# A change to a kernel

A Trainium2 kernel in raw Bass. Each change is traced through the code before it is run; then its result is given, and at the end why.

## The inputs

From the reference program:

~~~python
kernel_name = 'mk_dlrm_tower_d1_rec_r8_cf98f0'
~~~

The reference program's inputs, by name, type and shape:

~~~text
dense_ctx: float32 [1024, 16]
ids: int32 [1024, 39]
tbl_0: float32 [1250, 32]
tbl_1: float32 [12500, 32]
tbl_2: float32 [1000, 32]
tbl_3: float32 [1250, 32]
tbl_4: float32 [1000, 32]
tbl_5: float32 [1000, 32]
tbl_6: float32 [125000, 32]
tbl_7: float32 [1000, 32]
tbl_8: float32 [1250, 32]
tbl_9: float32 [1000, 32]
tbl_10: float32 [1000, 32]
tbl_11: float32 [1000, 32]
tbl_12: float32 [1250, 32]
tbl_13: float32 [12500, 32]
tbl_14: float32 [1250, 32]
tbl_15: float32 [125000, 32]
tbl_16: float32 [1250, 32]
tbl_17: float32 [12500, 32]
tbl_18: float32 [1250, 32]
tbl_19: float32 [1250, 32]
tbl_20: float32 [125000, 32]
tbl_21: float32 [12500, 32]
tbl_22: float32 [1000, 32]
tbl_23: float32 [125000, 32]
tbl_24: float32 [125000, 32]
tbl_25: float32 [1000, 32]
tbl_26: float32 [1000, 32]
tbl_27: float32 [1000, 32]
tbl_28: float32 [1000, 32]
tbl_29: float32 [1000, 32]
tbl_30: float32 [1000, 32]
tbl_31: float32 [1250, 32]
tbl_32: float32 [1000, 32]
tbl_33: float32 [125000, 32]
tbl_34: float32 [125000, 32]
tbl_35: float32 [12500, 32]
tbl_36: float32 [1000, 32]
tbl_37: float32 [12500, 32]
tbl_38: float32 [1000, 32]
W_top1: float32 [208, 512]
b_top1: float32 [512]
W_top2: float32 [512, 256]
b_top2: float32 [256]
W_top3: float32 [256, 1]
L0_rec_W1: float32 [1521, 128]
L0_rec_W2: float32 [2496, 128]
~~~

## The kernel

This version passes the check below. Parts that the changes do not touch are left out, as marked.

~~~python
from contextlib import ExitStack
import concourse.bass as bass
import numpy as np
from concourse import mybir
B = 1024
NF = 39
D = 32
K1 = 128
HALF = K1 // 2
K2 = 128
DC = 16
T1, T2 = 512, 256
P = 128
TILES = B // P
PAIRS = 4
GT = 512
GB = GT // D
QUAD = P // D
PARTS = 3
COPIES = P // NF
KX = COPIES * NF
HM = (NF + 1) // 2
IN_HALF = (HM, NF - HM)
GI = NF
GR = HALF + GI
GQ = 32
BLOCKS = [(0, 12, 0, 0, 0), (12, 24, 0, GQ, 0), (24, 36, 0, 2 * GQ, 0), (36, NF, 0, 3 * GQ, 0),
          (GQ, NF, GQ, 3 * GQ, NF - 36)]
GSLOTS = 12
NARR = 5
NPROD = 7
CH = 4
CHUNKS = D // CH
# ... lines 34 to 37 left out
I32 = mybir.dt.int32
ARRAYS_OF = [(0, 1), (1, 2), (1, 3), (0, 2), (2, 3), (0, 3), (0, 4)]
LAST_USE = [max(k for k, of in enumerate(ARRAYS_OF) if a in of) for a in range(NARR)]
# ... lines 41 to 48 left out
def looked_up(table_rows):
    fits = [f for f, rows in enumerate(table_rows) if rows_each(rows) and rows_each(rows) <= LOOKUP_PARTS]
    return fits[-LOOKUPS:]
def pieces():
    out = [(a, c * NF, base[a], NF) for a in range(1, 4) for c, base in enumerate(BASE_SETS)]
    return out + [(4, 0, LEFT_STEP, NF), (4, NF, 0, NF)]
def plan_products():
    fields = [[r % NF for r in range(KX)]] + [[None] * KX for _ in range(1, NARR)]
    for a, row, field, rows in pieces():
        fields[a][row:row + rows] = [(field + r) % NF for r in range(rows)]
    pair = [[(i, j) for i, j in zip(fields[a], fields[b]) if j is not None] for a, b in ARRAYS_OF]
    assert len({(min(p), max(p)) for rows in pair for p in rows}) == sum(map(len, pair)) == NF * (NF + 1) // 2
    return pair
ROWS_OF = [len(rows) for rows in plan_products()]
def constants():
    part = {"ident": np.eye(P, dtype=np.float32)}
    for each in range(1, LOOKUP_PARTS + 1):
        part[f"row{each}"] = (np.arange(P)[:, None] * each + np.arange(each)).astype(np.float32)
    part["mask"] = np.repeat((np.arange(P)[:, None] // D == np.arange(QUAD)).astype(np.float32), GI, 1)
    return part
def columns_of(part):
    at, out = 0, {}
    for name, a in part.items():
# ... lines 72 to 102 stand in the diff
    lookups = looked_up(table_rows)
    with ExitStack() as ctx:
        def sb(name, shape, dt=F32):
            return ctx.enter_context(nc.sbuf_tensor(name, shape, dt))
        def bank(name):
            return ctx.enter_context(nc.psum_tensor(name, [P, 512], F32))
        def sem(name):
# ... lines 110 to 119 stand in the diff
        w_top3 = sb("w_top3", [P, T2 // P])
# ... lines 121 to 130 stand in the diff
        x_apart = sb("x_apart", [P, 2, 2 * QUAD, QUAD * GI])
        m_sum = sb("m_sum", [P, HM, P])
        g_sum = sb("g_sum", [P, GSLOTS, P])
        z2 = sb("z2", [P, P])
        z1_odd = sb("z1_odd", [HALF, P])
        z1_dense = sb("z1_dense", [HALF + DC, 2, P])
        h1 = sb("h1", [P, T1 // P, P])
        h2 = sb("h2", [P, T2 // P, P])
        y = sb("y", [1, 2, P])
        room = prod[:, :, :, :].rearrange("p s k n -> p (s k n)")
        places = [rows_each(table_rows[f]) * D for f in lookups]
        width = sum(places)
        def spread(of):
            return [of[0:table_rows[f] // rows_each(table_rows[f]), sum(places[:i]):sum(places[:i + 1])]
                    for i, f in enumerate(lookups)]
        tables = spread(room[:, 0:width])
        tables_rest = spread(room[:, width:2 * width])
        at = 2 * width
        table_parts = []
        for k in range(PARTS):
            table_parts.append(spread(room[:, at:at + width // 2].bitcast(BF16)))
            at += width // 2
        head_ids = room[:, at:at + len(lookups) * P]
# ... lines 154 to 159 stand in the diff
        turned = bank("turned")
        misc = bank("misc")
        gram = ctx.enter_context(nc.psum_tensor("gram", [P, 2, 512], F32))
        def cf(name):
            return const[:, cols[name][0]:cols[name][1]]
        s_ids = sem("s_ids")
        s_const = sem("s_const")
        s_wpair = sem("s_wpair")
        s_wlayer2 = sem("s_wlayer2")
        s_wtop = sem("s_wtop")
        s_dense = [sem("s_dense0"), sem("s_dense1")]
# ... lines 171 to 180 stand in the diff
        table_hi = sem("table_hi")
        table_rest = sem("table_rest")
        table_mid = sem("table_mid")
        table_lo = sem("table_lo")
        one_hot_ready = sem("one_hot_ready")
        lookup_done = sem("lookup_done")
# ... lines 187 to 192 stand in the diff
        h1_done = sem("h1_done")
        h1_ready = sem("h1_ready")
        h2_done = sem("h2_done")
        h2_ready = sem("h2_ready")
# ... lines 197 to 204 stand in the diff
        htt_done = sem("htt_done")
        hx_hidden = sem("hx_hidden")
        xsel_done = sem("xsel_done")
        hx_fields = sem("hx_fields")
        apart_ready = sem("apart_ready")
# ... lines 210 to 219 stand in the diff
            sp.dma_start(ids[:, :, :], ap["ids"].rearrange("(t p) f -> p t f", p=P)).then_inc(s_ids, 16)
            sp.dma_start(head_ids_int[:, :], ap["head_ids"].partition_broadcast(P)).then_inc(s_head_ids, 16)
            sp.dma_start(const[:, :], ap["const"]).then_inc(s_const, 16)
            for i, f in enumerate(lookups):
# ... lines 224 to 233 stand in the diff
            sp.dma_start(w_top2[:, :, :], ap["W_top2"].rearrange("(k p) n -> p k n", p=P)).then_inc(s_wtop, 16)
# ... lines 235 to 344 stand in the diff
                for m in range(GSLOTS):
                    c = m % 2
# ... lines 347 to 381 stand in the diff
                pe.wait_ge(table_lo, i + 1)
                for c in range(each):
                    for k in range(PARTS):
                        last = nc.tensor.matmul(acc[:, i % 2, (i // 2) * D:(i // 2 + 1) * D],
                                                one_hot[i % 2][0:rows, c * P:(c + 1) * P],
                                                table_parts[k][i][:, c * D:(c + 1) * D],
                                                start=(c == 0 and k == 0), stop=(c == each - 1 and k == PARTS - 1))
# ... lines 389 to 524 stand in the diff
                act.wait_ge(table_rest, i + 1)
                nc.scalar.activation(table_parts[1][i], tables_rest[i], copy).then_inc(table_mid, 1)
            act.wait_ge(lookup_done, len(lookups))
# ... lines 528 to 586 stand in the diff
            nc.vector.memset(g_sum[:, :, :], 0.0).then_inc(zeroed, 1)
            nc.vector.memset(h2[:, 0, 0:1], 0.0).then_inc(xt_ready, 1)
            def match_ids(i):
                each = rows_each(table_rows[lookups[i]])
# ... lines 591 to 593 left out
                its = head_ids[0:rows, i * P:(i + 1) * P].rearrange("p (c b) -> p c b", c=1).to_broadcast([rows, each, P])
                row = cf(f"row{each}")[0:rows, :].rearrange("p (c b) -> p c b", b=1).to_broadcast([rows, each, P])
                nc.vector.tensor_tensor(one_hot[i % 2][0:rows, 0:each * P].rearrange("p (c b) -> p c b", c=each),
                                        its, row, ALU.is_equal).then_inc(one_hot_ready, 1)
            dve.wait_ge(s_const, 16)
            dve.wait_ge(head_ids_ready, 1)
            for i in range(len(lookups)):
                dve.wait_ge(table_hi, i + 1)
                nc.vector.tensor_tensor(tables_rest[i], tables[i], table_parts[0][i], ALU.subtract).then_inc(table_rest, 1)
                match_ids(i)
# ... lines 604 to 675 stand in the diff
    def rows(a):
        return np.asarray(a)
    lookups = looked_up([inputs[f"tbl_{f}"].shape[0] for f in range(NF)])
    w1 = rows(inputs["L0_rec_W1"]).reshape(NF, NF, K1)
    w_pair = np.zeros((P, NPROD, HALF), np.float32)
    w_pair_turned = np.zeros((P, NPROD, HALF), np.float32)
    for t, held in enumerate(plan_products()):
        for r, (i, j) in enumerate(held):
            w_pair[r, t] = w1[i, j, :HALF]
            if i != j:
                w_pair_turned[r, t] = w1[j, i, :HALF]
    w2 = rows(inputs["L0_rec_W2"]).reshape(NF, HALF, K2)
    w_layer2 = np.zeros((P, HM, K2), np.float32)
    for i in range(NF):
        par, m = i // HM, i % HM
        w_layer2[par * HALF:(par + 1) * HALF, m] = w2[i]
    w_final1 = np.zeros((P, GSLOTS, HALF), np.float32)
    w_final1_turned = np.zeros((P, GSLOTS, HALF), np.float32)
    for lo, hi, row, part, slot in BLOCKS:
        of = list(range(row, min(row + GQ, NF)))
        for c in range(lo, hi):
            w_final1[part:part + len(of), slot + c - lo] = w1[c, of, HALF:]
            if c >= GQ and row == 0:
                w_final1_turned[part:part + len(of), slot + c - lo] = w1[of, c, HALF:]
    arrays = {
        "ids": rows(inputs["ids"]),
        "head_ids": np.ascontiguousarray(rows(inputs["ids"])[:P, lookups].T).reshape(-1),
        "const": np.concatenate(list(constants().values()), 1),
        "w_pair": w_pair, "w_pair_turned": w_pair_turned, "w_layer2": w_layer2, "w_final1": w_final1,
        "w_final1_turned": w_final1_turned,
# ... lines 706 to 709 left out
        "dense_t": np.ascontiguousarray(rows(inputs["dense_ctx"]).T),
    }
    for f in range(NF):
        arrays[f"tbl_{f}"] = rows(inputs[f"tbl_{f}"])
    nc = bacc.Bacc("TRN2", target_bir_lowering=False, num_devices=1)
    ap = {k: nc.dram_tensor(f"in_{k}", a.shape, mybir.dt.from_np(a.dtype), kind="ExternalInput").ap()
          for k, a in arrays.items()}
# ... lines 717 to 720 left out
~~~

## The check

Each version is built for the chip and then run in the instruction-level simulator with its race detector on. The run must end, and the outputs must be finite and agree with the reference within bounds. A version can fail by a data race, a semaphore race, a deadlock, NaN or inf, wrong values, a read of memory that it has not written, or a refusal by the build. The simulator fills memory that was never written with NaN and refuses most reads of bytes that still belong to an earlier tile.

## Change 1, to the kernel above

~~~diff
--- before.py
+++ after.py
@@ -72,31 +72,6 @@
         out[name] = (at, at + a.shape[1])
         at += a.shape[1]
     return out, at
-class Tile:
-    def __init__(self, eng, reg, mul, add, slot, known, first=False, last=False):
-        self.eng, self.reg, self.mul, self.add, self.known = eng, reg, mul, add, known
-        self.slot, self.first, self.last = slot, first, last
-        self.turn = None if last else PAIRS - 1 if first else PAIRS - 2
-    def linear(self, by, plus):
-        if self.reg is None:
-            return by * self.add + plus
-        key = (by * self.mul, by * self.add + plus)
-        if key not in self.known:
-            self.known[key] = self.eng.snap(self.reg * key[0] + key[1])
-        return self.known[key]
-    def pairs(self, q):
-        return self.linear(PAIRS, q)
-    def starts(self, q, back=1):
-        return self.first and q < back
-    def tiles(self, n):
-        return self.linear(1, n)
-def over_tiles(eng, body):
-    body(Tile(eng, None, 0, 0, 0, {}, first=True))
-    with eng.Fori(0, (TILES - 2) // 2) as it:
-        known = {}
-        body(Tile(eng, it, 2, 1, 1, known))
-        body(Tile(eng, it, 2, 2, 0, known))
-    body(Tile(eng, None, 0, TILES - 1, 1, {}, last=True))
 def build(nc, ap, out):
     cols, ncols = columns_of(constants())
     table_rows = [ap[f"tbl_{f}"].shape[0] for f in range(NF)]
@@ -110,10 +85,8 @@
             return ctx.enter_context(nc.semaphore(name))
         const = sb("const", [P, ncols])
         w_pair = sb("w_pair", [P, NPROD, HALF])
-        w_pair_turned = sb("w_pair_turned", [P, NPROD, HALF])
         w_layer2 = sb("w_layer2", [P, HM, K2])
         w_final1 = sb("w_final1", [P, GSLOTS, HALF])
-        w_final1_turned = sb("w_final1_turned", [P, GSLOTS, HALF])
         w_top1_z2 = sb("w_top1_z2", [P, T1])
         w_top1_z1 = sb("w_top1_z1", [HALF + DC, T1])
         w_top2 = sb("w_top2", [P, T1 // P, T2])
@@ -121,10 +94,9 @@
         b_top1 = sb("b_top1", [P, T1 // P])
         b_top2 = sb("b_top2", [P, T2 // P])
         ids = sb("ids", [P, TILES, NF], I32)
-        ids_now = sb("ids_now", [P, 2, NF], I32)
         x = sb("x", [P, 2, NF, D])
         xt = sb("xt", [KX, 2, P * D])
-        arrays = sb("arrays", [KX, NARR - 1, 2 * GT])
+        arrays = sb("arrays", [KX, 2, NARR - 1, 2 * GT])
         prod = sb("prod", [P, 2, NPROD, 2 * GT])
         hidden_t = sb("hidden_t", [P, GT])
         hx = sb("hx", [P, 2, 2 * QUAD, GR])
@@ -154,6 +126,9 @@
         at += len(lookups) * P
         one_hot = [room[:, at + i * LOOKUP_PARTS * P // 2:at + (i + 1) * LOOKUP_PARTS * P // 2].bitcast(BF16)
                    for i in range(2)]
+        early = arrays[:, :, :, :].rearrange("p s a n -> p (s a n)")
+        w_pair_turned = early[:, 0:NPROD * HALF].rearrange("p (k n) -> p k n", n=HALF)
+        w_final1_turned = early[:, NPROD * HALF:NPROD * HALF + GSLOTS * HALF].rearrange("p (k n) -> p k n", n=HALF)
         head_ids_int = sb("head_ids_int", [P, len(lookups) * P], I32)
         acc = ctx.enter_context(nc.psum_tensor("acc", [P, 2, 512], F32))
         fresh = [bank("fresh0"), bank("fresh1")]
@@ -171,10 +146,9 @@
         gathered = [sem("gathered0"), sem("gathered1")]
         head_gathered = sem("head_gathered")
         zeroed = sem("zeroed")
+        apart_zeroed = sem("apart_zeroed")
         w_ready = sem("w_ready")
         final1_ready = sem("final1_ready")
-        ids_copied = sem("ids_copied")
-        gather_go = sem("gather_go")
         s_head_ids = sem("s_head_ids")
         s_table = [sem(f"s_table{i}") for i in range(len(lookups))]
         head_ids_ready = sem("head_ids_ready")
@@ -187,6 +161,8 @@
         looked_up_kept = sem("looked_up_kept")
         xtr_done = sem("xtr_done")
         xt_ready = sem("xt_ready")
+        xt_copied = sem("xt_copied")
+        first_copied = sem("first_copied")
         z_done = sem("z_done")
         z2_ready = sem("z2_ready")
         z1_ready = sem("z1_ready")
@@ -197,8 +173,7 @@
         y_done = sem("y_done")
         y_ready = sem("y_ready")
         y_out = sem("y_out")
-        xt_copied = [sem(f"xt_copied{q}") for q in range(PAIRS)]
-        array_ready = [None] + [sem(f"array_ready{a}") for a in range(1, NARR)]
+        array_ready = [None] + [[sem(f"array_ready{a}_{s}") for s in range(2)] for a in range(1, NARR)]
         prod_ready = [sem(f"prod_ready{k}") for k in range(NPROD)]
         main_done = sem("main_done")
         hidden_ready = sem("hidden_ready")
@@ -210,10 +185,11 @@
         gram_done = [sem("gram_done_a"), sem("gram_done_b")]
         last_kept = sem("last_kept")
         sums_kept = [sem("sums_kept_a"), sem("sums_kept_b")]
-        def gather_count(n, t):
-            if n.reg is None:
-                return 16 * NF * ((n.add + t + 1) // 2)
-            return n.eng.snap(n.reg * (16 * NF) + 16 * NF * ((n.add + t + 1) // 2))
+        def copied(eng, t, q):
+            if t == q == 0:
+                eng.wait_ge(first_copied, 16 * (COPIES - 1))
+            else:
+                eng.wait_ge(xt_copied, 16 * (COPIES - 1) * (t + 1))
         block = ctx.enter_context(nc.Block())
         @block.sync
         def _(sp):
@@ -224,10 +200,10 @@
                 sp.dma_start(tables[i], ap[f"tbl_{f}"].rearrange("(p c) d -> p (c d)", c=rows_each(table_rows[f])))\
                   .then_inc(s_table[i], 16)
             sp.dma_start(w_pair[:, :, :], ap["w_pair"]).then_inc(s_wpair, 16)
-            sp.dma_start(w_pair_turned[:, :, :], ap["w_pair_turned"]).then_inc(s_wpair, 16)
+            sp.dma_start(w_pair_turned, ap["w_pair_turned"][0:KX]).then_inc(s_wpair, 16)
             sp.dma_start(w_layer2[:, :, :], ap["w_layer2"]).then_inc(s_wlayer2, 16)
             sp.dma_start(w_final1[:, :, :], ap["w_final1"]).then_inc(s_wlayer2, 16)
-            sp.dma_start(w_final1_turned[:, :, :], ap["w_final1_turned"]).then_inc(s_wlayer2, 16)
+            sp.dma_start(w_final1_turned, ap["w_final1_turned"][0:KX]).then_inc(s_wlayer2, 16)
             sp.dma_start(w_top1_z1[0:HALF, :], ap["W_top1"][0:HALF, :]).then_inc(s_wtop, 16)
             sp.dma_start(w_top1_z2[:, :], ap["W_top1"][HALF:HALF + K2, :]).then_inc(s_wtop, 16)
             sp.dma_start(w_top1_z1[HALF:, :], ap["W_top1"][HALF + K2:, :]).then_inc(s_wtop, 16)
@@ -235,110 +211,92 @@
             sp.dma_start(w_top3[:, :], ap["W_top3"]).then_inc(s_wtop, 16)
             sp.dma_start(b_top1[:, :], ap["b_top1"]).then_inc(s_wtop, 16)
             sp.dma_start(b_top2[:, :], ap["b_top2"]).then_inc(s_wtop, 16)
-            both = 16 * (COPIES - 1)
-            def copy_fields(n, q):
-                tokens = slice(q * 2 * GT, (q + 1) * 2 * GT)
+            def build_arrays(t, q):
+                quarter = PAIRS * t + q
+                if q == 0 or quarter == 1:
+                    copied(sp, t, q)
+                if quarter == 0:
+                    sp.wait_ge(w_ready, 1)
+                    sp.wait_ge(final1_ready, 1)
+                for a, row, field, rows in pieces():
+                    if quarter >= 2:
+                        sp.wait_ge(prod_ready[LAST_USE[a]], quarter - 1)
+                    sp.dma_start(arrays[row:row + rows, quarter % 2, a - 1, :],
+                                 xt[field:field + rows, t % 2, q * 2 * GT:(q + 1) * 2 * GT])\
+                      .then_inc(array_ready[a][quarter % 2], 16)
+            def copy_fields(t, lo, hi, done):
+                sp.wait_ge(xt_ready, CHUNKS * (t + 1) + 1)
                 for c in range(1, COPIES):
-                    sp.dma_start(xt[c * NF:(c + 1) * NF, n.slot, tokens], xt[0:NF, n.slot, tokens])\
-                      .then_inc(xt_copied[q], 16)
-            def build_arrays(n, q, ahead=True):
-                for i, (a, row, field, rows) in enumerate(pieces()):
-                    if i == 1 and q + 1 < PAIRS and ahead:
-                        sp.wait_ge(xt_copied[q + 1], n.linear(both, both))
-                    elif not n.starts(q):
-                        sp.wait_ge(prod_ready[LAST_USE[a]], n.pairs(q))
-                    sp.dma_start(arrays[row:row + rows, a - 1, :],
-                                 xt[field:field + rows, n.slot, q * 2 * GT:(q + 1) * 2 * GT]).then_inc(array_ready[a], 16)
-            def tile(n):
-                sp.wait_ge(xt_ready, n.linear(CHUNKS, CHUNKS + 1))
-                copy_fields(n, 0)
-                sp.wait_ge(xt_copied[0], n.linear(both, both))
-                if n.first:
-                    build_arrays(n, 0, ahead=False)
-                    copy_fields(n, 1)
-                    sp.wait_ge(xt_copied[1], both)
-                else:
-                    copy_fields(n, 1)
-                    build_arrays(n, 0)
-                copy_fields(n, 2)
-                copy_fields(n, 3)
-                for q in range(1, PAIRS):
-                    build_arrays(n, q)
-            over_tiles(sp, tile)
+                    sp.dma_start(xt[c * NF:(c + 1) * NF, t % 2, lo:hi], xt[0:NF, t % 2, lo:hi]).then_inc(done, 16)
+            copy_fields(0, 0, 2 * GT, first_copied)
+            copy_fields(0, 2 * GT, P * D, xt_copied)
+            for t in range(TILES):
+                for q in range(PAIRS):
+                    build_arrays(t, q)
+                    if q == 2 and t + 1 < TILES:
+                        copy_fields(t + 1, 0, P * D, xt_copied)
             sp.wait_ge(y_out, 16 * TILES)
         @block.gpsimd
         def _(pool):
             pool.wait_ge(s_ids, 16)
-            def tile(n):
-                if not n.first:
-                    pool.wait_ge(xt_ready, n.linear(CHUNKS, 1 - CHUNKS))
-                pool.tensor_copy(ids_now[:, n.slot, :], ids[:, bass.ds(n.tiles(0), 1), :].rearrange("p a f -> p (a f)"))\
-                    .then_inc(ids_copied, 1)
-                pool.wait_ge(ids_copied, n.tiles(1))
-                pool.sem_inc(gather_go, 1)
+            for t in range(TILES):
+                if t >= 2:
+                    pool.wait_ge(xt_ready, CHUNKS * (t - 1) + 1)
                 for f in range(NF):
-                    if n.first and f in lookups:
+                    if t == 0 and f in lookups:
                         continue
-                    done = gathered[n.slot]
-                    if n.first:
+                    done = gathered[t % 2]
+                    if t == 0:
                         done = head_gathered
                     pool.indirect_dma_start(
-                        out=x[:, n.slot, f, :], out_offset=None, in_=ap[f"tbl_{f}"],
-                        in_offset=bass.IndirectOffsetOnAxis(ap=ids_now[:, n.slot, f:f + 1], axis=0),
+                        out=x[:, t % 2, f, :], out_offset=None, in_=ap[f"tbl_{f}"],
+                        in_offset=bass.IndirectOffsetOnAxis(ap=ids[:, t, f:f + 1], axis=0),
                     ).then_inc(done, 16)
-            over_tiles(pool, tile)
         @block.tensor
         def _(pe):
-            def transposes(n, t, c):
-                if n.reg is not None:
-                    nc.tensor.transpose(fresh[c % 2][:, 0:P], x[:, (n.slot + t) % 2, 0:P // D, :].rearrange("p f d -> p (f d)"),
-                                        cf("ident"))
+            def transposes(t, c):
                 for i in range(CH):
-                    last = nc.tensor.transpose(fresh[c % 2][0:NF, i * P:(i + 1) * P], x[:, (n.slot + t) % 2, :, c * CH + i],
-                                               cf("ident"))
+                    last = nc.tensor.transpose(fresh[c % 2][0:NF, i * P:(i + 1) * P], x[:, t % 2, :, c * CH + i], cf("ident"))
                 last.then_inc(xtr_done, 1)
-            def hidden(n, q, k):
-                if k == 0 and not n.starts(q, back=2):
-                    pe.wait_ge(hidden_ready, n.pairs(q - 1))
-                pe.wait_ge(prod_ready[k], n.pairs(q + 1))
+            def hidden(quarter, k):
+                if k == 0 and quarter >= 2:
+                    pe.wait_ge(hidden_ready, quarter - 1)
+                pe.wait_ge(prod_ready[k], quarter + 1)
                 rows = ROWS_OF[k]
                 for g in range(2):
-                    last = nc.tensor.matmul(acc[g * HALF:(g + 1) * HALF, q % 2, :], w_pair[0:rows, k, :],
-                                            prod[0:rows, q % 2, k, g * GT:(g + 1) * GT],
+                    last = nc.tensor.matmul(acc[g * HALF:(g + 1) * HALF, quarter % 2, :], w_pair[0:rows, k, :],
+                                            prod[0:rows, quarter % 2, k, g * GT:(g + 1) * GT],
                                             start=(k == 0), stop=(k == NPROD - 1))
                 if k == NPROD - 1:
                     last.then_inc(main_done, 1)
-            def turn_hidden(n, q):
-                if not n.starts(q):
-                    pe.wait_ge(hx_fields, n.pairs(q + 1))
-                pe.wait_ge(hidden_ready, n.pairs(q + 1))
+            def turn_hidden(quarter):
+                if quarter + 1 < PAIRS * TILES or quarter >= 1:
+                    pe.wait_ge(hx_fields, quarter + 1)
+                pe.wait_ge(hidden_ready, quarter + 1)
                 for u in range(QUAD):
                     last = nc.tensor.transpose(turned[:, u * P:(u + 1) * P], hidden_t[:, u * P:(u + 1) * P], cf("ident"))
                 last.then_inc(htt_done, 1)
-            def turn_fields(n, q):
+            def turn_fields(t, q):
+                if PAIRS * t + q >= 1:
+                    pe.wait_ge(hx_hidden, PAIRS * t + q)
                 for u in range(2 * QUAD):
                     at = q * 2 * GT + (u % 2) * GT + (u // 2) * P
-                    last = nc.tensor.transpose(turned[:, u * GI:(u + 1) * GI], xt[0:NF, n.slot, at:at + P],
+                    last = nc.tensor.transpose(turned[:, u * GI:(u + 1) * GI], xt[0:NF, t % 2, at:at + P],
                                                cf("ident")[0:NF, 0:NF])
                 last.then_inc(xsel_done, 1)
-            def gram_sums(n, q, g, at_end=False):
-                pe.wait_ge(hx_hidden, n.pairs(q + 1))
-                pe.wait_ge(hx_fields, n.pairs(q + 1))
-                pe.wait_ge(apart_ready, n.pairs(q + 1))
-                sums = gram
-                if at_end and g == 0:
-                    sums = acc
-                elif at_end:
-                    pe.wait_ge(sums_kept[1], n.pairs(q))
-                elif g == 1 or not n.starts(q):
-                    pe.wait_ge(sums_kept[1 - g], n.pairs(q + g))
+            def gram_sums(quarter, g, sums=gram):
+                pe.wait_ge(hx_hidden, quarter + 1)
+                pe.wait_ge(hx_fields, quarter + 1)
+                pe.wait_ge(apart_ready, quarter + 1)
+                if sums is gram and (g == 1 or quarter >= 1):
+                    pe.wait_ge(sums_kept[1 - g], quarter + g)
                 for u in range(QUAD):
                     last = nc.tensor.matmul(sums[0:GR, u // 2, (u % 2) * QUAD * GI:(u % 2 + 1) * QUAD * GI],
-                                            hx[:, q % 2, 2 * u + g, :], x_apart[:, q % 2, 2 * u + g, :],
+                                            hx[:, quarter % 2, 2 * u + g, :], x_apart[:, quarter % 2, 2 * u + g, :],
                                             start=True, stop=True)
                 last.then_inc(gram_done[g], 1)
-            def layer2(n):
-                pe.wait_ge(sums_kept[1], n.pairs(0))
+            def layer2(t):
+                pe.wait_ge(sums_kept[1], PAIRS * (t + 1))
                 for m in range(HM):
                     nc.tensor.matmul(misc[:, 0:P], w_layer2[:, m, :], m_sum[:, m, :],
                                      start=(m == 0), stop=(m == HM - 1))
@@ -347,35 +305,30 @@
                     last = nc.tensor.matmul(misc[c * HALF:(c + 1) * HALF, P:2 * P], w_final1[:, m, :],
                                             g_sum[:, m, :], start=(m < 2), stop=(m >= GSLOTS - 2))
                 last.then_inc(z_done, 1)
-            def tower1(n):
-                slot = 1 - n.slot
-                pe.wait_ge(z2_ready, n.tiles(0))
-                pe.wait_ge(s_dense[slot], dense_loads(n))
+            def tower1(t):
+                pe.wait_ge(z2_ready, t + 1)
+                pe.wait_ge(s_dense[t % 2], 16 * (t // 2 + 1))
                 for c in range(T1 // P):
                     nc.tensor.matmul(misc[:, c * P:(c + 1) * P], w_top1_z2[:, c * P:(c + 1) * P], z2[:, :],
                                      start=True, stop=False)
                     if c == 0:
-                        pe.wait_ge(z1_ready, n.tiles(0))
+                        pe.wait_ge(z1_ready, t + 1)
                     last = nc.tensor.matmul(misc[:, c * P:(c + 1) * P], w_top1_z1[:, c * P:(c + 1) * P],
-                                            z1_dense[:, slot, :], start=False, stop=True)
+                                            z1_dense[:, t % 2, :], start=False, stop=True)
                 last.then_inc(h1_done, 1)
-            def tower2(n):
-                pe.wait_ge(h1_ready, n.tiles(0))
+            def tower2(t):
+                pe.wait_ge(h1_ready, t + 1)
                 for c in range(T2 // P):
                     for k in range(T1 // P):
                         last = nc.tensor.matmul(misc[:, c * P:(c + 1) * P], w_top2[:, k, c * P:(c + 1) * P], h1[:, k, :],
                                                 start=(k == 0), stop=(k == T1 // P - 1))
                 last.then_inc(h2_done, 1)
-            def tower3(n):
-                pe.wait_ge(h2_ready, n.tiles(0))
+            def tower3(t):
+                pe.wait_ge(h2_ready, t + 1)
                 for k in range(T2 // P):
                     last = nc.tensor.matmul(misc[0:1, 0:P], w_top3[:, k:k + 1], h2[:, k, :],
                                             start=(k == 0), stop=(k == T2 // P - 1))
                 last.then_inc(y_done, 1)
-            def dense_loads(n):
-                if n.reg is None:
-                    return 16 * ((n.add - 1) // 2 + 1)
-                return n.eng.snap(n.reg * 16 + 16 * ((n.add - 1) // 2 + 1))
             for i, f in enumerate(lookups):
                 rows, each = tables[i].shape[0], rows_each(table_rows[f])
                 pe.wait_ge(one_hot_ready, i + 1)
@@ -389,136 +342,141 @@
                 last.then_inc(lookup_done, 1)
             for _ in range(WARM_UP):
                 nc.tensor.matmul(fresh[0][:, 0:ncols], cf("ident"), const[:, :], start=True, stop=True)
-            first = Tile(pe, None, 0, 0, 0, {}, first=True)
             pe.wait_ge(looked_up_kept, len(lookups))
             pe.wait_ge(head_gathered, 16 * (NF - len(lookups)))
             for c in range(CHUNKS):
                 if c >= 2:
                     pe.wait_ge(xt_ready, c)
-                transposes(first, 0, c)
+                transposes(0, c)
             pe.wait_ge(w_ready, 1)
             pe.wait_ge(s_wlayer2, 3 * 16)
             pe.wait_ge(final1_ready, 1)
             pe.wait_ge(s_wtop, 7 * 16)
-            def pair(n, q):
-                tower = not n.first
-                def chunk(c):
-                    if n.turn and q == (n.turn if c >= CHUNKS // 2 else n.turn - 1):
-                        if c == 0:
-                            pe.wait_ge(gathered[1 - n.slot], gather_count(n, 1))
-                        pe.wait_ge(xt_ready, n.linear(CHUNKS, CHUNKS + c))
-                        transposes(n, 1, c)
-                chunk(4)
-                if not n.starts(q, back=2):
-                    gram_sums(n, q - 2, 1)
-                chunk(5)
-                if not n.starts(q):
-                    turn_hidden(n, q - 1)
-                hidden(n, q, 0)
-                chunk(6)
-                hidden(n, q, 1)
-                chunk(7)
-                if tower and q == 3:
-                    tower2(n)
-                hidden(n, q, 2)
-                if tower and q == 1:
-                    layer2(n)
-                if not n.starts(q):
-                    gram_sums(n, q - 1, 0)
-                turn_fields(n, q)
-                chunk(0)
-                hidden(n, q, 3)
-                chunk(1)
-                hidden(n, q, 4)
-                chunk(2)
-                hidden(n, q, 5)
-                if tower and q == 1:
-                    tower1(n)
-                if tower and q == 3:
-                    tower3(n)
-                chunk(3)
-                hidden(n, q, 6)
-            def tile(n):
+            def next_fields(t, c):
+                if c == 0:
+                    pe.wait_ge(gathered[(t + 1) % 2], 16 * NF * ((t + 1 + 1) // 2))
+                pe.wait_ge(xt_ready, CHUNKS * (t + 1) + c)
+                transposes(t + 1, c)
+            def quarter_of(t, q):
+                now = PAIRS * t + q
+                turn = t + 1 < TILES and q in (1, 2)
+                c = (q - 1) * CHUNKS // 2
+                if now >= 2:
+                    gram_sums(now - 2, 1)
+                if turn:
+                    next_fields(t, c)
+                    next_fields(t, c + 1)
+                hidden(now, 0)
+                hidden(now, 1)
+                if now >= 1:
+                    turn_hidden(now - 1)
+                if turn:
+                    next_fields(t, c + 2)
+                if t >= 1 and q == 3:
+                    tower2(t - 1)
+                hidden(now, 2)
+                hidden(now, 3)
+                if t >= 1 and q == 1:
+                    layer2(t - 1)
+                if t >= 1 and q == 2:
+                    tower1(t - 1)
+                if now >= 1:
+                    gram_sums(now - 1, 0)
+                turn_fields(t, q)
+                if turn:
+                    next_fields(t, c + 3)
+                hidden(now, 4)
+                hidden(now, 5)
+                hidden(now, 6)
+                if t >= 1 and q == 3:
+                    tower3(t - 1)
+            for t in range(TILES):
                 for q in range(PAIRS):
-                    pair(n, q)
-            over_tiles(pe, tile)
-            end = Tile(pe, None, 0, TILES, 0, {})
-            gram_sums(end, -2, 1)
-            turn_hidden(end, -1)
-            gram_sums(end, -1, 0, at_end=True)
+                    quarter_of(t, q)
+            end = PAIRS * TILES
+            gram_sums(end - 2, 1)
+            turn_hidden(end - 1)
+            gram_sums(end - 1, 0, acc)
             pe.wait_ge(last_kept, 1)
-            gram_sums(end, -1, 1, at_end=True)
+            gram_sums(end - 1, 1)
             pe.wait_ge(last_kept, 3)
-            layer2(end)
-            pe.wait_ge(z2_ready, end.tiles(0))
-            tower1(end)
-            tower2(end)
-            tower3(end)
+            layer2(TILES - 1)
+            tower1(TILES - 1)
+            tower2(TILES - 1)
+            tower3(TILES - 1)
         @block.scalar
         def _(act):
             copy = ACT.Copy
             act.wait_ge(s_head_ids, 16)
             nc.scalar.activation(head_ids, head_ids_int[:, :], copy).then_inc(head_ids_ready, 1)
-            def keep_transposes(n, t, c):
-                slot = (n.slot + t) % 2
-                act.wait_ge(xtr_done, n.linear(CHUNKS, CHUNKS * t + c + 1))
-                if c == 0 and not n.first:
-                    act.wait_ge(prod_ready[NPROD - 1], n.pairs(0))
-                    act.wait_ge(xsel_done, n.pairs(0))
-                at = xt[0:NF, slot, :].rearrange("p (b d) -> p b d", d=D)[:, :, c * CH:(c + 1) * CH]
+            def keep_transposes(t, c):
+                act.wait_ge(xtr_done, CHUNKS * t + c + 1)
+                if c == 0 and t >= 2:
+                    act.wait_ge(prod_ready[NPROD - 1], PAIRS * (t - 1))
+                    act.wait_ge(xsel_done, PAIRS * (t - 1))
+                at = xt[0:NF, t % 2, :].rearrange("p (b d) -> p b d", d=D)[:, :, c * CH:(c + 1) * CH]
                 nc.scalar.activation(at, fresh[c % 2][0:NF, :].rearrange("p (d b) -> p b d", d=CH), copy).then_inc(xt_ready, 1)
-            def keep_hidden(n, q):
-                act.wait_ge(main_done, n.pairs(q + 1))
-                nc.scalar.activation(hidden_t[:, :], acc[:, q % 2, :], copy).then_inc(hidden_ready, 1)
-            def keep_turned_hidden(n, q):
-                act.wait_ge(htt_done, n.pairs(q + 1))
-                nc.scalar.activation(hx[:, q % 2, :, 0:HALF], turned[:, :].rearrange("p (u j) -> p u j", j=HALF), copy)\
+            def keep_hidden(quarter):
+                act.wait_ge(main_done, quarter + 1)
+                if quarter >= 1:
+                    act.wait_ge(htt_done, quarter)
+                nc.scalar.activation(hidden_t[:, :], acc[:, quarter % 2, :], copy).then_inc(hidden_ready, 1)
+            def keep_turned_hidden(quarter):
+                act.wait_ge(htt_done, quarter + 1)
+                nc.scalar.activation(hx[:, quarter % 2, :, 0:HALF], turned[:, :].rearrange("p (u j) -> p u j", j=HALF), copy)\
                     .then_inc(hx_hidden, 1)
-            def keep_fields(n, q):
-                act.wait_ge(xsel_done, n.pairs(q + 1))
-                nc.scalar.activation(hx[:, q % 2, :, HALF:GR],
+            def keep_fields(quarter):
+                act.wait_ge(xsel_done, quarter + 1)
+                if quarter >= 2:
+                    act.wait_ge(gram_done[1], quarter - 1)
+                nc.scalar.activation(hx[:, quarter % 2, :, HALF:GR],
                                      turned[:, 0:2 * QUAD * GI].rearrange("p (u i) -> p u i", i=GI), copy)\
                     .then_inc(hx_fields, 1)
-            def keep_sums(n, q, g, blocks=BLOCKS, of=gram):
-                act.wait_ge(gram_done[g], n.pairs(q + 1))
-                src = of[:, :, 0:2 * QUAD * GI].rearrange("p h (b i) -> p h b i", i=GI)
-                at = (q % PAIRS) * 2 * GB + g * GB
+            def keep_sums(quarter, g, blocks=BLOCKS, of=gram):
+                act.wait_ge(gram_done[g], quarter + 1)
+                if quarter % PAIRS == 0 and g == 0 and quarter >= PAIRS:
+                    act.wait_ge(z_done, quarter // PAIRS)
+                src = of[:, :, 0:2 * QUAD * GI].rearrange("p h (b i) -> p i h b", i=GI)
+                at = (quarter % PAIRS) * 2 * GB + g * GB
                 for half, fields in enumerate(IN_HALF):
                     to = m_sum[half * HALF:(half + 1) * HALF, 0:fields, at:at + GB]
-                    last = nc.scalar.activation(to.rearrange("p m (h b) -> p h b m", h=2),
-                                                src[0:HALF, :, :, half * HM:half * HM + fields], copy)
+                    last = nc.scalar.activation(to.rearrange("p m (h b) -> p m h b", h=2),
+                                                src[0:HALF, half * HM:half * HM + fields, :, :], copy)
                 for lo, hi, row, part, slot in blocks:
                     rows = min(GQ, NF - row)
                     to = g_sum[part:part + rows, slot:slot + hi - lo, at:at + GB]
-                    last = nc.scalar.activation(to.rearrange("p m (h b) -> p h b m", h=2),
-                                                src[HALF + row:HALF + row + rows, :, :, lo:hi], copy)
+                    last = nc.scalar.activation(to.rearrange("p m (h b) -> p m h b", h=2),
+                                                src[HALF + row:HALF + row + rows, lo:hi, :, :], copy)
                 last.then_inc(sums_kept[g], 1)
-            def keep_z(n):
-                act.wait_ge(z_done, n.tiles(0))
+            def keep_z(t):
+                act.wait_ge(z_done, t + 1)
                 nc.scalar.activation(z1_odd[:, :], misc[HALF:P, P:2 * P], copy)
-                nc.scalar.activation(z1_dense[0:HALF, 1 - n.slot, :], misc[0:HALF, P:2 * P], copy)
+                nc.scalar.activation(z1_dense[0:HALF, t % 2, :], misc[0:HALF, P:2 * P], copy)
                 nc.scalar.activation(z2[:, :], misc[:, 0:P], copy).then_inc(z2_ready, 1)
-            def relu1(n):
-                act.wait_ge(h1_done, n.tiles(0))
+            def relu1(t):
+                act.wait_ge(h1_done, t + 1)
                 for c in range(T1 // P):
                     last = nc.scalar.activation(h1[:, c, :], misc[:, c * P:(c + 1) * P], ACT.Relu,
                                                 bias=b_top1[:, c:c + 1])
                 last.then_inc(h1_ready, 1)
-            def relu2(n):
-                act.wait_ge(h2_done, n.tiles(0))
+            def relu2(t):
+                act.wait_ge(h2_done, t + 1)
                 for c in range(T2 // P):
                     last = nc.scalar.activation(h2[:, c, :], misc[:, c * P:(c + 1) * P], ACT.Relu,
                                                 bias=b_top2[:, c:c + 1])
                 last.then_inc(h2_ready, 1)
-            def keep_y(n):
-                act.wait_ge(y_done, n.tiles(0))
-                nc.scalar.activation(y[0:1, 1 - n.slot, :], misc[0:1, 0:P], copy).then_inc(y_ready, 1)
-            def load_dense(n):
-                act.dma_start(z1_dense[HALF:, n.slot, :], ap["dense_t"][:, bass.ds(n.linear(P, 0), P)])\
-                   .then_inc(s_dense[n.slot], 16)
-            def store_y(n):
-                act.wait_ge(y_ready, n.tiles(0))
-                act.dma_start(out[:, bass.ds(n.linear(P, -P), P)], y[0:1, 1 - n.slot, :]).then_inc(y_out, 16)
+            def keep_y(t):
+                act.wait_ge(y_done, t + 1)
+                if t >= 2:
+                    act.wait_ge(y_out, 16 * (t - 1))
+                nc.scalar.activation(y[0:1, t % 2, :], misc[0:1, 0:P], copy).then_inc(y_ready, 1)
+            def load_dense(t):
+                if t >= 2:
+                    act.wait_ge(h1_done, t - 1)
+                act.dma_start(z1_dense[HALF:, t % 2, :], ap["dense_t"][:, t * P:(t + 1) * P]).then_inc(s_dense[t % 2], 16)
+            def store_y(t):
+                act.wait_ge(y_ready, t + 1)
+                act.dma_start(out[:, t * P:(t + 1) * P], y[0:1, t % 2, :]).then_inc(y_out, 16)
             for i in range(len(lookups)):
                 act.wait_ge(s_table[i], 16)
                 nc.scalar.activation(table_parts[0][i], tables[i], copy).then_inc(table_hi, 1)
@@ -528,59 +486,55 @@
             for i, f in enumerate(lookups):
                 nc.scalar.activation(x[:, 0, f, :], acc[:, i % 2, (i // 2) * D:(i // 2 + 1) * D], copy)\
                   .then_inc(looked_up_kept, 1)
-            first = Tile(act, None, 0, 0, 0, {}, first=True)
             act.wait_ge(zeroed, 2)
             for c in range(CHUNKS):
-                keep_transposes(first, 0, c)
+                keep_transposes(0, c)
             act.wait_ge(s_wtop, 7 * 16)
-            def pair(n, q):
-                tower = not n.first
-                def chunk(c):
-                    if n.turn and q == (n.turn if c >= CHUNKS // 2 else n.turn - 1):
-                        keep_transposes(n, 1, c)
+            def quarter_of(t, q):
+                now = PAIRS * t + q
+                turn = t + 1 < TILES and q in (1, 2)
+                c = (q - 1) * CHUNKS // 2
                 if q == 0:
-                    load_dense(n)
-                if not n.starts(q):
-                    keep_hidden(n, q - 1)
-                chunk(4)
-                chunk(5)
-                if not n.starts(q):
-                    keep_turned_hidden(n, q - 1)
-                if not n.starts(q, back=2):
-                    keep_sums(n, q - 2, 1)
-                chunk(6)
-                chunk(7)
-                if tower and q == 3:
-                    relu2(n)
-                if tower and q == 1:
-                    keep_z(n)
-                keep_fields(n, q)
-                chunk(0)
-                if not n.starts(q):
-                    keep_sums(n, q - 1, 0)
-                chunk(1)
-                chunk(2)
-                if tower and q == 1:
-                    relu1(n)
-                if tower and q == 3:
-                    keep_y(n)
-                    store_y(n)
-                chunk(3)
-            def tile(n):
+                    load_dense(t)
+                if now >= 1:
+                    keep_hidden(now - 1)
+                if turn:
+                    keep_transposes(t + 1, c)
+                    keep_transposes(t + 1, c + 1)
+                if now >= 2:
+                    keep_sums(now - 2, 1)
+                if now >= 1:
+                    keep_turned_hidden(now - 1)
+                if turn:
+                    keep_transposes(t + 1, c + 2)
+                if t >= 1 and q == 3:
+                    relu2(t - 1)
+                if t >= 1 and q == 1:
+                    keep_z(t - 1)
+                if t >= 1 and q == 2:
+                    relu1(t - 1)
+                keep_fields(now)
+                if turn:
+                    keep_transposes(t + 1, c + 3)
+                if now >= 1:
+                    keep_sums(now - 1, 0)
+                if t >= 1 and q == 3:
+                    keep_y(t - 1)
+                    store_y(t - 1)
+            for t in range(TILES):
                 for q in range(PAIRS):
-                    pair(n, q)
-            over_tiles(act, tile)
-            end = Tile(act, None, 0, TILES, 0, {})
-            keep_hidden(end, -1)
-            keep_turned_hidden(end, -1)
-            keep_sums(end, -2, 1, [])
-            keep_sums(end, -1, 0, [], acc)
-            keep_sums(end, -1, 1, [])
-            keep_z(end)
-            relu1(end)
-            relu2(end)
-            keep_y(end)
-            store_y(end)
+                    quarter_of(t, q)
+            end = PAIRS * TILES
+            keep_hidden(end - 1)
+            keep_turned_hidden(end - 1)
+            keep_sums(end - 2, 1, [])
+            keep_sums(end - 1, 0, [], acc)
+            keep_sums(end - 1, 1, [])
+            keep_z(TILES - 1)
+            relu1(TILES - 1)
+            relu2(TILES - 1)
+            keep_y(TILES - 1)
+            store_y(TILES - 1)
         @block.vector
         def _(dve):
             nc.vector.memset(m_sum[:, HM - 1, :], 0.0).then_inc(zeroed, 1)
@@ -604,72 +558,66 @@
                 dve.wait_ge(table_mid, i + 1)
                 nc.vector.tensor_tensor(table_parts[2][i], tables_rest[i], table_parts[1][i], ALU.subtract)\
                   .then_inc(table_lo, 1)
+            nc.vector.memset(x_apart[:, :, :, :], 0.0).then_inc(apart_zeroed, 1)
             dve.wait_ge(s_wpair, 2 * 16)
-            nc.vector.tensor_tensor(w_pair[:, :, :], w_pair[:, :, :], w_pair_turned[:, :, :], ALU.add).then_inc(w_ready, 1)
+            nc.vector.tensor_tensor(w_pair[0:KX, :, :], w_pair[0:KX, :, :], w_pair_turned, ALU.add).then_inc(w_ready, 1)
             dve.wait_ge(s_wlayer2, 3 * 16)
-            nc.vector.tensor_tensor(w_final1[:, :, :], w_final1[:, :, :], w_final1_turned[:, :, :], ALU.add)\
+            nc.vector.tensor_tensor(w_final1[0:KX, :, :], w_final1[0:KX, :, :], w_final1_turned, ALU.add)\
               .then_inc(final1_ready, 1)
-            def multiply(n, q, k0, k1):
-                tile_of, pair_of = divmod(q, PAIRS)
-                slot = (n.slot + tile_of) % 2
-                both = 16 * (COPIES - 1)
-                dve.wait_ge(xt_copied[pair_of], n.linear(both, both * (tile_of + 1)))
-                if not n.starts(q, back=2):
-                    dve.wait_ge(main_done, n.pairs(q - 1))
+            def multiply(quarter, k0, k1):
+                t, q = divmod(quarter, PAIRS)
+                copied(dve, t, q)
+                if quarter >= 2:
+                    dve.wait_ge(main_done, quarter - 1)
                 for k in range(k0, k1):
                     rows = ROWS_OF[k]
                     operands = []
                     for of in ARRAYS_OF[k]:
                         if of:
                             loads = 16 * len([p for p in pieces() if p[0] == of])
-                            dve.wait_ge(array_ready[of], n.linear(PAIRS * loads, (q + 1) * loads))
-                            operands.append(arrays[0:rows, of - 1, :])
+                            dve.wait_ge(array_ready[of][quarter % 2], loads * (quarter // 2 + 1))
+                            operands.append(arrays[0:rows, quarter % 2, of - 1, :])
                         else:
-                            operands.append(xt[0:rows, slot, pair_of * 2 * GT:(pair_of + 1) * 2 * GT])
-                    nc.vector.tensor_tensor(prod[0:rows, q % 2, k, :], *operands, ALU.mult).then_inc(prod_ready[k], 1)
-            def set_apart(n, q):
-                dve.wait_ge(hx_fields, n.pairs(q + 1))
-                src = hx[:, q % 2, :, HALF:GR]
-                mask = cf("mask").rearrange("p (b i) -> p b i", i=GI)
+                            operands.append(xt[0:rows, t % 2, q * 2 * GT:(q + 1) * 2 * GT])
+                    nc.vector.tensor_tensor(prod[0:rows, quarter % 2, k, :], *operands, ALU.mult).then_inc(prod_ready[k], 1)
+            def set_apart(quarter):
+                dve.wait_ge(hx_fields, quarter + 1)
+                if quarter >= 2:
+                    dve.wait_ge(gram_done[1], quarter - 1)
                 for b in range(QUAD):
-                    last = nc.vector.tensor_tensor(
-                        x_apart[:, q % 2, :, b * GI:(b + 1) * GI], src,
-                        mask[:, b:b + 1, :].to_broadcast([P, 2 * QUAD, GI]), ALU.mult)
+                    last = nc.vector.tensor_copy(
+                        x_apart[b * D:(b + 1) * D, quarter % 2, :, b * GI:(b + 1) * GI],
+                        hx[b * D:(b + 1) * D, quarter % 2, :, HALF:GR])
                 last.then_inc(apart_ready, 1)
-            def add_z1(n):
-                dve.wait_ge(z2_ready, n.tiles(0))
-                z1 = z1_dense[0:HALF, 1 - n.slot, :]
-                nc.vector.tensor_tensor(z1, z1, z1_odd[:, :], ALU.add)\
-                  .then_inc(z1_ready, 1)
-            multiply(Tile(dve, None, 0, 0, 0, {}, first=True), 0, 0, NPROD)
-            def pair(n, q):
-                more = not (n.last and q == PAIRS - 1)
-                if q == PAIRS - 1:
-                    set_apart(n, q)
+            def add_z1(t):
+                dve.wait_ge(z2_ready, t + 1)
+                z1 = z1_dense[0:HALF, t % 2, :]
+                nc.vector.tensor_tensor(z1, z1, z1_odd[:, :], ALU.add).then_inc(z1_ready, 1)
+            dve.wait_ge(apart_zeroed, 1)
+            multiply(0, 0, NPROD)
+            for t in range(TILES):
+                for q in range(PAIRS):
+                    now = PAIRS * t + q
+                    more = now + 1 < PAIRS * TILES
+                    if more and q != PAIRS - 1:
+                        multiply(now + 1, 0, 5)
+                    set_apart(now)
+                    if t >= 1 and q == 1:
+                        add_z1(t - 1)
                     if more:
-                        multiply(n, q + 1, 0, NPROD)
-                else:
-                    multiply(n, q + 1, 0, 5)
-                    if not n.first and q == 1:
-                        add_z1(n)
-                    set_apart(n, q)
-                    multiply(n, q + 1, 5, NPROD)
-            def tile(n):
-                for q in range(PAIRS):
-                    pair(n, q)
-            over_tiles(dve, tile)
-            end = Tile(dve, None, 0, TILES, 0, {})
-            for q, g, of in ((-2, 1, gram), (-1, 0, acc), (-1, 1, gram)):
-                dve.wait_ge(gram_done[g], end.pairs(q + 1))
-                src = of[:, :, 0:2 * QUAD * GI].rearrange("p h (b i) -> p h b i", i=GI)
-                at = (q % PAIRS) * 2 * GB + g * GB
+                        multiply(now + 1, 0 if q == PAIRS - 1 else 5, NPROD)
+            end = PAIRS * TILES
+            for quarter, g, of in ((end - 2, 1, gram), (end - 1, 0, acc), (end - 1, 1, gram)):
+                dve.wait_ge(gram_done[g], quarter + 1)
+                src = of[:, :, 0:2 * QUAD * GI].rearrange("p h (b i) -> p i h b", i=GI)
+                at = (quarter % PAIRS) * 2 * GB + g * GB
                 for lo, hi, row, part, slot in BLOCKS:
                     rows = min(GQ, NF - row)
                     to = g_sum[part:part + rows, slot:slot + hi - lo, at:at + GB]
-                    last = nc.vector.tensor_copy(to.rearrange("p m (h b) -> p h b m", h=2),
-                                                 src[HALF + row:HALF + row + rows, :, :, lo:hi])
+                    last = nc.vector.tensor_copy(to.rearrange("p m (h b) -> p m h b", h=2),
+                                                 src[HALF + row:HALF + row + rows, lo:hi, :, :])
                 last.then_inc(last_kept, 1)
-            add_z1(end)
+            add_z1(TILES - 1)
 def kernel(**inputs):
     import concourse.bacc as bacc
     from concourse.bass_utils import run_bass_kernel_spmd
~~~

### Trace

1. The diff, hunk by hunk.
 - `Tile`/`over_tiles` go; the loops become Python loops over `t` and `q`.
 - `w_pair_turned` and `w_final1_turned` lose their own [P, ...] buffers. `ids_now` goes. `arrays` becomes `[KX, 2, NARR - 1, 2 * GT]`.
 - `early` overlays both turned weights on `arrays`, which has KX partitions.
 - Semaphores: `apart_zeroed`, `xt_copied` (one), `first_copied`, `array_ready[a][s]`; `ids_copied` and `gather_go` go.
 - SP: turned weights loaded as `[0:KX]`; new `build_arrays` and `copy_fields`.
 - Pool: offsets straight from `ids`.
 - PE and ACT: reordered per quarter, with explicit WAR waits; `keep_y` waits on `y_out`.
 - DVE: `x_apart` memset; weight adds on `[0:KX]`; `set_apart` as four 32-partition copies.

2. Space. KX = 3*39 = 117. Arrays grow by 16384 B; 1792+3072+312 = 5176 B go. The large buffers are prod 57344, xt 32768, arrays 32768, m_sum and w_layer2 10240 each, x and x_apart 9984 each, hx 6592, g_sum 6144. With the small ones the sum is about 200000 B, plus 512 B per lookup, against about 212992 B usable. `LOOKUPS` is left out, but a refusal is not indicated.

3. Do the turned weights survive until they are added? `early` takes columns 0..447 and 448..1215, all in slot 0 of `arrays`. The first overwrite is quarter 0's DMA, behind `sp.wait_ge(w_ready, 1)` and `sp.wait_ge(final1_ready, 1)`. Quarter 1 follows on SP. Both adds follow `s_wpair` 32 and `s_wlayer2` 48, the full sums. The lifetime closes.

4. Do 117 rows hold all turned weights? For `w_pair`, rows are indices into `held`, at most KX, so 0..116 is complete. For `w_final1`, rows come from `BLOCKS`. Its fourth entry is `(36, NF, 0, 3 * GQ, 0)`: lo 36, hi 39, row 0, part 96, slot 0. `of` is 0..31, so `w_final1_turned[part:part + len(of), ...]` fills partitions 96..127, slots 0..2. The condition `c >= GQ and row == 0` holds for c = 36, 37, 38. Partitions 117..127 therefore carry `w1[of, c, HALF:]` for of = 21..31.
 The load `ap["w_final1_turned"][0:KX]` and the add `w_final1[0:KX, :, :]` both drop those 11 rows. That is 33 pairs per output column.

5. Does something else supply them? `layer2` multiplies all 128 partitions of `w_final1[:, m, :]` by `g_sum[:, m, :]`. `keep_sums` writes g_sum partitions 96..127 for that block (32 rows from PSUM partition 64). The fifth block only supplies fields 32..38 against 32..38, at slots 3 to 9. The order (j, c) with j below 32 and c in 36..38 is carried only by the turned weight. For j = 21..31 it is lost, so z1 lacks 33 of its terms in every tile. The numbers stay finite: `w_final1` itself was loaded with 128 rows. With random weights of one scale and independent fields this is about a tenth of z1's spread. How much reaches y depends on input scales that are not printed.

6. Copies of fields. `first_copied` takes 32, and `xt_copied` takes 32 for tile 0's rest, then 32 a tile. SP waits for 32 at quarter 1, before it issues tile 1's copies, so DVE's wait for 32 cannot be met by tile 1's increments. Tile 7 needs 256, reached the same way. Closed.

7. `array_ready[a][s]`. Quarter 2 loads slot 0 after `prod_ready[LAST_USE[a]]` >= 1. That product ran after DVE saw the full load count of quarter 0. Quarter 31 waits for 30, and DVE expects loads * 16 on slot 1. Both the count and the WAR close.

8. Can SP block the pipeline at `copy_fields(t + 1)`? It waits for xt_ready 8(t+2)+1 before building quarter 4t+3. Chunk 7 is transposed in PE's quarter 4t+2 after `turn_fields`, which needs hidden 0..3 of 4t+2, `apart_ready` 4t+2 and, for t >= 1, z1_ready t. DVE delivers all of these in its iteration 4t+1, before it stops at quarter 4t+3. ACT then keeps chunk 7 after `keep_fields(4t+2)`. No cycle.

9. Gathers. `gathered[(t + 1) % 2]` expects 624*((t+2)//2): 624 for tiles 1 and 2, 1248 for tile 3. Tile 0 uses `head_gathered`, so slot 0 starts at tile 2. Pool's tile 2 waits for xt_ready 9, tile 7 for 49. That orders the rewrite of `x` after its transposes. Closed.

10. `turned`, hx and x_apart. `turn_hidden(now-1)` waits for hx_fields >= now and `turn_fields(now)` for hx_hidden >= now, so the bank alternates cleanly. `keep_fields(now)` and `set_apart(now)` wait for gram_done[1] >= now-1, covering quarter now-2. `keep_turned_hidden(now-1)` follows `keep_sums(now-2, 1)` on ACT. The memset of `x_apart` fills what the 32-partition copies skip, and their starts 0, 32, 64, 96 match.

11. misc, m_sum and the tower. `layer2(t-1)` waits for sums_kept[1] >= 4t, whose ACT work follows the last `keep_y`. `keep_sums(4t, 0)` waits for z_done >= t. `load_dense(t)` waits for h1_done >= t-1. At the end, `gram_sums(31, 1)` waits for sums_kept[0] >= 32 and last_kept 1, and `layer2(7)` for last_kept 3. Closed.

12. `keep_y(2)` waits for y_out >= 16 with stores 0 and 1 both issued, and nothing waits for store 0 before store 1 is issued. The Trainium skill's DMA page says DMAs sharing a semaphore can fill each other's count, so that 16 does not prove store 0 complete. This is a possible semaphore race. A whole tile passes between the stores, and the passing kernel reused `y` with no such wait at all, so whether the detector objects is open.

13. Weighing. The certain fault is step 4: partitions 117..127 of the turned final weights are never added, on any schedule, and z1 is wrong but finite. The `y_out` count is possible but less sure, and would be reported earlier if flagged. A pass remains possible if z1 weighs little in y. The forecast is wrong values.

Verdict before the run: it gives wrong values (chance of passing: 27 in 100).

### Result

The version failed with a semaphore race.

~~~text
SemaphoreRace: Activation (I-5006) waits for semaphore $146 y_out >= 16, which can be met by Activation (I-4741) (incremented it to 16) and also by Activation (I-4874) (incremented it to 32): on hardware the wait may pass after either.
~~~

## Trying a fix

Step 12 found it: `keep_y(2)` is the wait for `y_out` >= 16, and stores 0 and 1 raise the count to 16 and 32. Counting every earlier store makes the wait unambiguous. Step 4's missing weight rows are mended too, by an overlay on all 128 partitions.

~~~diff
--- before.py
+++ after.py
@@ -129,5 +129,6 @@
         early = arrays[:, :, :, :].rearrange("p s a n -> p (s a n)")
         w_pair_turned = early[:, 0:NPROD * HALF].rearrange("p (k n) -> p k n", n=HALF)
-        w_final1_turned = early[:, NPROD * HALF:NPROD * HALF + GSLOTS * HALF].rearrange("p (k n) -> p k n", n=HALF)
+        early_sums = m_sum[:, :, :].rearrange("p m n -> p (m n)")
+        w_final1_turned = early_sums[:, 0:GSLOTS * HALF].rearrange("p (k n) -> p k n", n=HALF)
         head_ids_int = sb("head_ids_int", [P, len(lookups) * P], I32)
         acc = ctx.enter_context(nc.psum_tensor("acc", [P, 2, 512], F32))
@@ -204,5 +205,5 @@
             sp.dma_start(w_layer2[:, :, :], ap["w_layer2"]).then_inc(s_wlayer2, 16)
             sp.dma_start(w_final1[:, :, :], ap["w_final1"]).then_inc(s_wlayer2, 16)
-            sp.dma_start(w_final1_turned, ap["w_final1_turned"][0:KX]).then_inc(s_wlayer2, 16)
+            sp.dma_start(w_final1_turned, ap["w_final1_turned"]).then_inc(s_wlayer2, 16)
             sp.dma_start(w_top1_z1[0:HALF, :], ap["W_top1"][0:HALF, :]).then_inc(s_wtop, 16)
             sp.dma_start(w_top1_z2[:, :], ap["W_top1"][HALF:HALF + K2, :]).then_inc(s_wtop, 16)
@@ -469,5 +470,5 @@
                 act.wait_ge(y_done, t + 1)
                 if t >= 2:
-                    act.wait_ge(y_out, 16 * (t - 1))
+                    act.wait_ge(y_out, 16 * t)
                 nc.scalar.activation(y[0:1, t % 2, :], misc[0:1, 0:P], copy).then_inc(y_ready, 1)
             def load_dense(t):
@@ -563,5 +564,5 @@
             nc.vector.tensor_tensor(w_pair[0:KX, :, :], w_pair[0:KX, :, :], w_pair_turned, ALU.add).then_inc(w_ready, 1)
             dve.wait_ge(s_wlayer2, 3 * 16)
-            nc.vector.tensor_tensor(w_final1[0:KX, :, :], w_final1[0:KX, :, :], w_final1_turned, ALU.add)\
+            nc.vector.tensor_tensor(w_final1[:, :, :], w_final1[:, :, :], w_final1_turned, ALU.add)\
               .then_inc(final1_ready, 1)
             def multiply(quarter, k0, k1):
~~~

`keep_y(t)` now needs all t earlier stores, and store t is issued only after that wait, so no other increment can meet it. The final count stays 128. The turned final weights borrow 768 columns of `m_sum`, clear of its memset slice; ACT first overwrites them behind `gram_done`, which PE raises after `final1_ready`. Space does not grow. The remaining risk is an unlisted race or wrong values the first message hid; a pass is likely. Chance of passing: 83 in 100.

The patched version passed the check.

The pass confirms that `16 * t` removes the ambiguous wait: it counts every store issued so far. It adds more order than needed, because slot `t % 2` of `y` was last read by store t - 2, yet `keep_y(t)` now waits for store t - 1 as well. The `m_sum` hunk was not tested alone, so step 4's effect stays unproven. `sp.wait_ge(final1_ready, 1)` no longer guards `arrays`. The patched version was not run on a chip.

## Why change 1 failed

A wait that either of two unordered increments can meet is refused, as the message states. The Trainium skill's DMA page gives the ground: DMA completion is not FIFO per issuing engine. Here the count races, but the bytes of `y` are ordered by another path. `load_dense(2)` follows store 0 on ACT's queue, and its 16 rows on both sides put it on all 16 rings. `tower1(2)` waits for that load, and `keep_y(2)` follows `tower1(2)`. Within one ring a later packet's write comes after an earlier packet's read, so store 0 has read `y` slot 0 by then. The passing kernel's one wait on `y_out` was `sp.wait_ge(y_out, 16 * TILES)`, for all stores; its dense loads order the reuse of `y` in the same way. By this reading the wait in `keep_y` could also be dropped; that was not run.

The trace in hindsight. Step 12 had the wait, both stores and the skill's rule, then left it open: "A whole tile passes between the stores, and the passing kernel reused `y` with no such wait at all". Neither remark bears on it. Elapsed time is no order, and a kernel without a partial wait cannot have a partial wait that two increments meet. The check lists a semaphore race among its failures, so step 12 should have decided the verdict.

Step 13 therefore ranked wrongly: it put wrong values first, though the race is met during the run, before outputs are compared.

Step 4's count is right: partitions 117 to 127, slots 0 to 2, 33 pairs per output column. The patched version does not have this fault: it places `w_final1_turned` in `m_sum` and loads and adds all 128 partitions.

To carry over. For a wait for a partial count on a semaphore, check whether an increment that the wait does not count is ordered neither after the wait nor after the increments that it counts. If so, the count does not say which of them have come, however far apart the DMAs are issued.
